# A change to a kernel

A Trainium2 kernel in Tile for eight cores. Each change is traced through the code before it is run; then its result is given, and at the end why.

## The inputs

From the reference program:

~~~python
kernel_name = 'mk_xattn_seq_d2_seqx_r8_6352cd'
~~~

The reference program's inputs, by name, type and shape, before any split over the cores:

~~~text
x: bfloat16 [64, 128, 160]
ctx_2048: bfloat16 [64, 77, 256]
fside_S_0: bfloat16 [128]
L0_xattn_a1_wq: bfloat16 [160, 1280]
L0_xattn_a1_wk: bfloat16 [160, 1280]
L0_xattn_a1_wv: bfloat16 [160, 1280]
L0_xattn_a1_wo: bfloat16 [1280, 160]
L0_xattn_a1_bo: bfloat16 [160]
L0_xattn_a2_wq: bfloat16 [160, 1280]
L0_xattn_a2_wk: bfloat16 [256, 1280]
L0_xattn_a2_wv: bfloat16 [256, 1280]
L0_xattn_a2_wo: bfloat16 [1280, 160]
L0_xattn_a2_bo: bfloat16 [160]
L0_xattn_ff_w1: bfloat16 [160, 1280]
L0_xattn_ff_b1: bfloat16 [1280]
L0_xattn_ff_w2: bfloat16 [640, 160]
L0_xattn_ff_b2: bfloat16 [160]
L0_xattn_ln1_g: bfloat16 [160]
L0_xattn_ln1_b: bfloat16 [160]
L0_xattn_ln2_g: bfloat16 [160]
L0_xattn_ln2_b: bfloat16 [160]
L0_xattn_ln3_g: bfloat16 [160]
L0_xattn_ln3_b: bfloat16 [160]
L1_xattn_W_q: bfloat16 [160, 160]
L1_xattn_W_k: bfloat16 [256, 160]
L1_xattn_W_v: bfloat16 [256, 160]
L1_xattn_W_k_ip: bfloat16 [256, 160]
L1_xattn_W_v_ip: bfloat16 [256, 160]
L1_xattn_W_out: bfloat16 [160, 160]
L1_xattn_b_out: bfloat16 [160]
~~~

## The kernel

This version passes the check below.

~~~python
import numpy as np
import concourse.bass as bass
import concourse.tile as tile
from concourse import mybir
BF = mybir.dt.bfloat16
F32 = mybir.dt.float32
AF = mybir.ActivationFunctionType
OP = mybir.AluOpType
AX = mybir.AxisListType
NB = 8
H = 20
C = 160
T = 77
TT = 73
def input_shard_spec():
    return {
        "x": (("core_a", "core_b", "hbm"), None, None),
        "ctx_2048": (("core_a", "core_b", "hbm"), None, None),
    }
def _consts():
    p = np.arange(128)
    c = np.zeros((128, 352), np.float32)
    for f in range(4):
        c[:, f] = ((p // 8) % 4) == f
    for h in range(H):
        c[:, 4 + h] = (p // 8) == h
        c[:, 24 + h] = (16 + (p % 32) // 8) == h
    col = np.arange(C)
    c[:80, 44:204] = (p[:80, None] // 4) == (col[None, :] // 8)
    c[:, 204:332] = np.eye(128)
    c[:, 332:352] = (p[:, None] % 32) == np.arange(H)[None, :]
    return c
class _Engine:
    def __init__(self, eng, name, sch):
        self.eng, self.name, self.sch = eng, name, sch
    def __getattr__(self, op):
        f = getattr(self.eng, op)
        def call(*a, **kw):
            out = kw.get("out", a[0] if a else None)
            ins = [v for v in list(a[1:]) + list(kw.values()) if hasattr(v, "shape") and hasattr(v, "dtype")]
            self.sch.note(self.name, op, out, ins, kw)
            return f(*a, **kw)
        return call
class _Engines:
    def __init__(self, nc, sch):
        self.nc = nc
        self.tensor = _Engine(nc.tensor, "pe", sch)
        self.vector = _Engine(nc.vector, "v", sch)
        self.scalar = _Engine(nc.scalar, "a", sch)
        self.gpsimd = _Engine(nc.gpsimd, "p", sch)
        self.sync = nc.sync
def _cols(ap):
    n = 1
    for d in ap.shape[1:]:
        n *= d
    return n
class Sched:
    def __init__(self):
        self.free = {"pe": 0.0, "a": 0.0, "v": 0.0, "p": 0.0}
        self.rows = [0.0] * 4
        self.streams = []
        self.t, self.last = 0.0, None
        self.banks, self.bank_free = [], {}
        self.kind = False
        self.filler = None
        self.count = {}
        self.wrote, self.piece = None, False
    def hop(self, src, dst):
        if not src or src == dst:
            return 127.0 if src and src != "pe" else 0.0
        return 200.0 if src == "pe" else 230.0 if dst == "pe" else 135.0
    def note(self, eng, op, out, ins, kw):
        n = max([_cols(x) for x in ins + [out]]) if out is not None else 0
        t0 = self.free[eng]
        if self.last != eng or self.piece:
            t0 = max(t0, self.t + self.hop(self.last, eng))
        self.piece = False
        if eng == "pe":
            rows, n = ins[0].shape[0], _cols(out)
            tick = int(t0 // TICK)
            c = max(26.0, n * 0.513 + 2) if self.count.get(tick - 1, 0) >= 3060 else max(30.0, n * 0.833)
            self.count[tick] = self.count.get(tick, 0) + n * rows / 128.0
            if kw.get("tile_position") is not None and rows < 128:
                c = c * (0.82 if c < n * 0.8 else 1.0) + 38
                g = range(kw["tile_position"][0] // 32, (kw["tile_position"][0] + rows) // 32)
            else:
                g = range(4)
            t0 = max([t0] + [self.rows[i] for i in g])
            for i in g:
                self.rows[i] = t0 + c
            self.cost = c * len(g) / 4.0
            self.free["pe"] = t0 + (c if len(g) == 4 else 16)
            self.t = max(self.rows)
            self.last, self.wrote = eng, None
            return
        if eng == "a":
            c = 55 + 0.833 * n + (38 if n <= 80 else 0)
            for key in ("bias", "scale"):
                if hasattr(kw.get(key), "shape"):
                    c += 94 if n > 80 else 47
        elif eng == "v":
            psum = any(x.dtype == F32 and "bank" in str(x.tensor.name) for x in ins)
            if op == "reciprocal":
                c = 70 + 5.4 * _cols(out)
            elif op in ("tensor_tensor", "tensor_reduce", "scalar_tensor_tensor", "bn_stats", "reduce_sum") or psum:
                c = 65 + 1.04 * n
            else:
                c = 65 + 0.5 * n
            for key in ("scalar", "scalar1", "scalar2"):
                if hasattr(kw.get(key), "shape"):
                    c += 61
        elif op == "memset":
            c = 40.0
        else:
            wide = ins and ins[0].dtype == F32
            c = 70 + (1.15 if op == "tensor_copy" else 4.3 if op == "tensor_scalar" else 2.3 if wide else 1.87) * n
        if eng == "pe":
            c *= 0.5
        self.cost = c
        if eng != "pe" and self.last == eng and any(str(x.tensor.name) == self.wrote for x in ins):
            t0 += 127
        self.wrote = str(out.tensor.name) if out is not None else None
        self.free[eng] = self.t = t0 + c
        self.last = eng
    def spawn(self, gen, rank, at=None):
        e = {"gen": gen, "ready": self.t if at is None else at, "need": 0, "eng": "v", "order": rank, "done": False, "n": 0, "join": [], "last": None}
        self.streams.append(e)
        self.step(e, first=True)
        return e
    def step(self, e, first=False):
        saved = (self.t, self.last)
        e["n"] += 1
        self.t, self.last = e["ready"], None if first else e["last"]
        self.t = max(self.t, e.get("start", 0))
        self.piece = True
        try:
            w = next(e["gen"])
        except StopIteration:
            e["done"] = True
            self.streams.remove(e)
            w = 0
        e["acc"] = max(e.get("acc", 0), self.t)
        e["ready"], e["last"], e["join"] = e["acc"], self.last, []
        if isinstance(w, tuple):
            w, e["ready"] = w
            e["last"] = self.last if e["ready"] == self.t else "pe"
        if isinstance(w, list):
            e["join"], e["need"], e["eng"] = w, 0, "v"
        elif isinstance(w, str) and w[0].isdigit():
            e["need"], e["eng"], e["cons"] = int(w[0]), "pe", "any" if w[1] == "*" else w[1]
        else:
            e["need"], e["eng"] = 0, w or "v"
        if first:
            self.t, self.last = saved
    def noise(self, a, b):
        v = (int(a * 10 + 20) * 7919 + b * 104729 + SEED * 15485863) & 0xffffffff
        v = (v * 2654435761 + 12345) & 0xffffffff
        v ^= v >> 15
        return ((v * 2246822519) & 0xffffffff) / 4294967296.0
    def at(self, eng):
        return min(self.free["a"], self.free["v"]) if eng == "any" else self.free[eng]
    def start(self, e):
        if any(not j["done"] for j in e["join"]):
            return None
        t = max([e["ready"]] + [j["ready"] for j in e["join"]])
        if e["need"]:
            if len(self.banks) < e["need"]:
                return None
            t = max(t, sorted(self.bank_free[b] for b in self.banks)[e["need"] - 1])
        return t + self.hop(e["last"], e["eng"])
    def run(self):
        while self.streams:
            best = None
            for e in self.streams:
                t = self.start(e)
                if t is None:
                    continue
                k = max(t, self.at(e["eng"]))
                if e["need"]:
                    k = max(k, self.at(e["cons"]) - LEAD)
                key = (k + JITTER * self.noise(e["order"], e["n"]), e["order"])
                if best is None or key < best[0]:
                    best = (key, e, t)
            assert best, "no stream can go on"
            if TRACE is not None:
                e0 = best[1]
                r0 = max([e0["ready"]] + [j["ready"] for j in e0["join"]])
                TRACE.append((best[2], e0["order"], e0["gen"].__name__, e0["eng"], best[2] - r0, max(0, self.at(e0["eng"]) - best[2]), e0["need"], e0["gen"].gi_frame.f_lineno if not e0["gen"].gi_yieldfrom else e0["gen"].gi_yieldfrom.gi_frame.f_lineno))
            _, e, t = best
            if e["eng"] == "pe" and self.filler:
                self.filler(t)
            e["start"] = t - self.hop(e["last"], e["eng"])
            e["ready"] = e["start"]
            self.step(e)
class K:
    def __init__(self, tc, ins, outs, wp, ap, pp):
        self.sch = Sched()
        self.tc, self.nc, self.ins, self.outs = tc, _Engines(tc.nc, self.sch), ins, outs
        self.wp, self.ap_, self.pp = wp, ap, pp
        self.kept, self.bank, self.held = {}, [], {}
        for i in range(8):
            t = pp.tile([128, 512], F32, name="bank%d" % i)
            self.sch.banks.append(i)
            self.sch.bank_free[i] = 0.0
            self.bank.append(t)
    def wt(self, shape, dt, name):
        return self.wp.tile(shape, dt, name=name)
    def lt(self, lane, name, shape, dt):
        key = "%s_%s" % (name, lane)
        if key not in self.kept:
            self.kept[key] = self.ap_.tile(shape, dt, name=key)
        return self.kept[key]
    def sm(self, dt=F32):
        t = min(self.sch.banks, key=lambda b: self.sch.bank_free[b])
        self.sch.banks.remove(t)
        ap = self.bank[t][:]
        if dt != F32:
            ap = ap.bitcast(dt)
        self.held[id(ap)] = (t, ap)
        return ap
    def free(self, *aps):
        for ap in aps:
            t, _ = self.held.pop(id(ap))
            self.sch.banks.append(t)
            self.sch.bank_free[t] = self.sch.t + 100
    def act(self, out, in_, func, **kw):
        kind = func == AF.Gelu
        if kind != self.sch.kind:
            self.sch.kind = kind
            self.sch.free["a"] += 1283
            if not kind:
                self.nc.nc.scalar.preload_act_table_set("natural_log_exp_and_others")
        self.nc.scalar.activation(out, in_, func, **kw)
    def lighter(self, n):
        f, t = self.sch.free, self.sch.t
        return "a" if max(f["a"], t) + 0.833 * n <= max(f["v"], t) + 1.04 * n + BIAS else "v"
    def spare(self, n):
        f, t = self.sch.free, self.sch.t
        a = max(f["a"], t) + 0.833 * n + 55
        return a < max(f["v"], t) + 1.04 * n + 65 + BIAS and max(f["p"], a) < max(f["v"], t) + POOL_SLACK
    def ev(self, e, out, in_):
        if e == "any":
            e = self.lighter(_cols(out))
        if e == "a":
            self.nc.scalar.activation(out, in_, AF.Copy)
        else:
            self.nc.vector.tensor_copy(out, in_)
    def filler(self, t):
        sch = self.sch
        if not sch.banks:
            return
        t0 = sch.free["pe"]
        n = int((t - t0 - 60) / 275)
        if n <= 0:
            return
        b = min(sch.banks, key=lambda b: sch.bank_free[b])
        if sch.bank_free[b] > t0:
            return
        keep = (sch.t, sch.last)
        sch.t, sch.last = t0, "pe"
        while t - sch.free["pe"] > FILL_GAP:
            tick = int(sch.free["pe"] // TICK)
            have, part = sch.count.get(tick, 0), (sch.free["pe"] / TICK) % 1.0
            if have >= FILL * part:
                sch.free["pe"] = min(t, sch.free["pe"] + 150)
                continue
            self.nc.tensor.matmul(self.bank[b][:], lhsT=self.idt[:], rhs=self.wq1[0][:, 0:512], start=True, stop=True)
        sch.t, sch.last = keep
    def load(self):
        nc, ins = self.nc, self.ins
        S, G = nc.sync, nc.nc.gpsimd
        tab = nc.nc.inline_tensor(_consts(), name="ktab")
        self.cst = self.wt([128, 352], F32, "cst")
        self.x = self.wt([128, NB, C], BF, "xin")
        self.y = self.x
        vec = self.wt([32, C], BF, "vec")
        nc.vector.memset(vec[:], 0.0)
        self.lnb = self.wt([128, 3], F32, "lnb")
        nc.vector.memset(self.lnb[:, 2:3], 0.5 * 17 * float(np.log(2.0)) + float(np.log(0.5 * 8.0 ** 0.5)))
        nc.vector.memset(self.lnb[:, 0:1], 0.5 * 17 * float(np.log(2.0)))
        nc.vector.memset(self.lnb[:, 1:2], 1e-5)
        self.ones = self.wt([128, 1], BF, "ones")
        nc.vector.memset(self.ones[:], 1.0)
        S.dma_start(out=self.x[:, 0:4, :], in_=ins["x"][0:4].rearrange("b p f -> p b f"))
        S.dma_start(out=self.cst[:], in_=tab[:, :])
        for i, n in enumerate(["ln1_g", "ln1_b", "ln2_g", "ln2_b", "ln3_g", "ln3_b"]):
            G.dma_start(out=vec[i:i + 1, :], in_=ins["L0_xattn_" + n].unsqueeze(0))
        def proj(n):
            w = ins[n]
            m = self.wt([128, 1280], BF, n + "m")
            t = self.wt([128, 1280], BF, n + "t")
            S.dma_start(out=m[:], in_=w[0:128, :])
            return m, t
        def tails(n, t):
            for g in range(4):
                S.dma_start(out=t[32 * g:32 * g + 32, :], in_=ins[n][128:160, :])
        def whole(n, k, width=C):
            t = self.wt([128, k, width], BF, n + "w")
            S.dma_start(out=t[:], in_=ins[n].rearrange("(c p) n -> p c n", p=128))
            return t
        def full(n):
            m, t = proj(n)
            S.dma_start(out=t[:], in_=ins[n][128:160, :].unsqueeze(0).to_broadcast([4, 32, 1280]))
            return m, t
        self.wq1 = full("L0_xattn_a1_wq")
        self.wk1 = full("L0_xattn_a1_wk")
        self.wv1 = full("L0_xattn_a1_wv")
        S.dma_start(out=self.x[:, 4:8, :], in_=ins["x"][4:8].rearrange("b p f -> p b f"))
        self.vec2 = vec2 = self.wt([32, 128], BF, "vec2")
        nc.vector.memset(vec2[:], 0.0)
        S.dma_start(out=vec2[0:10, :], in_=ins["L0_xattn_ff_b1"].rearrange("(c p) -> c p", p=128))
        S.dma_start(out=vec2[10:11, :], in_=ins["fside_S_0"].unsqueeze(0))
        self.ctx = self.P1("l1")[0:T].rearrange("p j n -> p (j n)")[:, 0:NB * 256].rearrange("p (b f) -> p b f", f=256)
        S.dma_start(out=self.ctx, in_=ins["ctx_2048"].rearrange("b t f -> t b f"))
        self.bb = self.wt([128, 4, C], BF, "bb")
        for i, n in enumerate(["L0_xattn_a1_bo", "L0_xattn_a2_bo", "L0_xattn_ff_b2", "L1_xattn_b_out"]):
            S.dma_start(out=self.bb[:, i, :], in_=ins[n].unsqueeze(0).to_broadcast([128, C]))
        self.wo1 = whole("L0_xattn_a1_wo", 10)
        self.wk2 = whole("L0_xattn_a2_wk", 2, 1280)
        self.wv2 = whole("L0_xattn_a2_wv", 2, 1280)
        self.wq2 = full("L0_xattn_a2_wq")
        self.wo2 = whole("L0_xattn_a2_wo", 10)
        self.ipc = self.wt([32, 256], BF, "ipc")
        S.dma_start(out=self.ipc[:], in_=ins["ctx_2048"][:, TT:T, :])
        self.Wki = whole("L1_xattn_W_k_ip", 2)
        self.Wvi = whole("L1_xattn_W_v_ip", 2)
        self.w1 = full("L0_xattn_ff_w1")
        self.w2 = whole("L0_xattn_ff_w2", 5)
        self.Wk = whole("L1_xattn_W_k", 2)
        self.Wv = whole("L1_xattn_W_v", 2)
        def square(n):
            m = self.wt([128, 256], BF, n + "m")
            t = self.wt([32, 256], BF, n + "t")
            S.dma_start(out=m[:, 0:C], in_=ins[n][0:128, :])
            S.dma_start(out=t[:, 0:C], in_=ins[n][128:160, :])
            return m, t
        self.Wq = square("L1_xattn_W_q")
        self.Wo = square("L1_xattn_W_out")
        self.idt = self.wt([128, 128], BF, "idt")
        nc.vector.tensor_copy(self.idt[:], self.cst[:, 204:332])
        self.sel = self.wt([128, H], BF, "sel")
        nc.vector.tensor_copy(self.sel[:], self.cst[:, 332:352])
        self.vec = vec
        self.cols = self.wt([128, 64], F32, "cols")
        self.cols2 = self.wt([128, 32], F32, "cols2")
        self.xr = self.wt([128, NB, C], F32, "xr")
        self.ctxT = self.wt([128, 2, NB, T], BF, "ctxT")
    def P1(self, ln):
        return self.lt(ln, "P1", [128, 5, 512], BF)[:]
    def onehot(self, r, h, n):
        return self.sel[r:r + 32, h:h + 1].to_broadcast([32, n])
    def param_cols(self):
        nc = self.nc
        yield "1v"
        ps = self.sm(BF)
        nc.tensor.transpose(ps[:, 0:32], self.vec[:, 0:128], self.idt[0:32, 0:32])
        for g in range(4):
            nc.tensor.transpose(ps[32 * g:32 * g + 32, 32:64], self.vec[:, 128:160], self.idt[0:32, 0:32], tile_position=(0, 32 * g))
        yield "v"
        nc.vector.tensor_copy(self.cols[:], ps[:, 0:64])
        self.free(ps)
    def more_cols(self):
        nc = self.nc
        yield "1v"
        ps = self.sm(BF)
        nc.tensor.transpose(ps[:, 0:32], self.vec2[:, :], self.idt[0:32, 0:32])
        yield "v"
        nc.vector.tensor_copy(self.cols2[:], ps[:, 0:32])
        self.free(ps)
    def ctx_all(self):
        nc = self.nc
        for k in range(2):
            for b0 in range(0, NB, 4):
                yield "1v"
                ps = self.sm(BF)
                for i in range(4):
                    nc.tensor.transpose(ps[:, i * 80:i * 80 + T], self.ctx[:, b0 + i, 128 * k:128 * k + 128], self.idt[0:T, 0:T])
                yield "v"
                nc.vector.tensor_copy(
                    self.ctxT[:, k, b0:b0 + 4, :],
                    ps[:, 0:320].rearrange("p (b t) -> p b t", t=80)[:, :, 0:T])
                self.free(ps)
    def ip_all(self):
        nc = self.nc
        sq = self.lt("l0", "tmp", [128, 256], F32)[0:32, :]
        ss = self.lt(0, "ipss", [32, 4], F32)
        self.ipnT = self.wt([128, 2, 32], BF, "ipnT")
        self.kip = self.wt([128, 2, NB, H, 4], BF, "kip")
        self.vip = self.wt([80, NB, C], BF, "vip")
        yield "p"
        for w in (*self.Wq, *self.Wo):
            rep = w[:, 128:160].unsqueeze(1)
            nc.gpsimd.tensor_copy(
                w[:, 160:256].rearrange("p (g k) -> p g k", g=3),
                rep.to_broadcast([rep.shape[0], 3, 32]))
        yield "v"
        nc.vector.tensor_tensor(out=sq[:], in0=self.ipc[:], in1=self.ipc[:], op=OP.mult)
        nc.vector.reduce_sum(ss[:, 0:1], sq[:], axis=AX.X)
        nc.vector.tensor_scalar(out=ss[:, 1:2], in0=ss[:, 0:1], scalar1=1e-24, scalar2=None, op0=OP.max)
        yield "a"
        self.act(ss[:, 1:2], ss[:, 1:2], AF.Ln, scale=2.0 ** 17)
        self.act(ss[:, 2:3], ss[:, 1:2], AF.Exp, scale=-0.5, bias=self.lnb[0:32, 0:1])
        yield "v"
        ipn = self.lt(0, "ipn", [32, 256], BF)
        nc.vector.tensor_scalar(out=ipn[:], in0=self.ipc[:], scalar1=ss[:, 2:3], scalar2=None, op0=OP.mult)
        ipT = self.lt(0, "ipT", [128, 2, 32], BF)
        yield "1v"
        ps = self.sm(BF)
        for k in range(2):
            nc.tensor.transpose(ps[:, 32 * k:32 * k + 32], self.ipc[:, 128 * k:128 * k + 128], self.idt[0:32, 0:32])
            nc.tensor.transpose(ps[:, 64 + 32 * k:96 + 32 * k], ipn[:, 128 * k:128 * k + 128], self.idt[0:32, 0:32])
        yield "v"
        nc.vector.tensor_copy(ipT[:], ps[:, 0:64].rearrange("p (k n) -> p k n", k=2))
        nc.vector.tensor_copy(self.ipnT[:], ps[:, 64:128].rearrange("p (k n) -> p k n", k=2))
        self.free(ps)
        for m in range(2):
            yield "1v"
            ps = self.sm()
            n = 128 if m == 0 else 32
            for k in range(2):
                nc.tensor.matmul(ps[0:n, 0:32], lhsT=self.Wki[:, k, 128 * m:128 * m + n], rhs=ipT[:, k, :], start=(k == 0), stop=(k == 1))
            yield "a"
            kk = self.lt(0, "ipk", [128, 2, 32], BF)
            self.ev("a", kk[0:n, m, :], ps[0:n, 0:32])
            self.free(ps)
            for b in range(NB):
                yield "p"
                nc.gpsimd.tensor_tensor(
                    out=self.kip[0:n, m, b],
                    in0=kk[0:n, m, 4 * b:4 * b + 4].unsqueeze(1).to_broadcast([n, H, 4]),
                    in1=self.cst[0:n, 4 + 20 * m:24 + 20 * m].unsqueeze(2).to_broadcast([n, H, 4]), op=OP.mult)
        ipR = self.P1("l0").rearrange("p j n -> p (j n)")[:, 0:1280].rearrange("p (k b h n) -> p k b h n", k=2, b=NB, n=4)
        for k in range(2):
            yield "p"
            nc.gpsimd.tensor_copy(
                ipR[:, k], ipT[:, k, :].rearrange("p (b n) -> p b n", n=4).unsqueeze(2).to_broadcast([128, NB, H, 4]))
        for b0, n in ((0, 3), (3, 3), (6, 2)):
            yield "1v"
            ps = self.sm()
            for b in range(b0, b0 + n):
                o = ps[0:80, (b - b0) * C:(b - b0) * C + C]
                for k in range(2):
                    nc.tensor.matmul(o, lhsT=ipR[:, k, b].rearrange("p h n -> p (h n)"), rhs=self.Wvi[:, k, :], start=(k == 0), stop=(k == 1))
            yield "v"
            nc.vector.tensor_tensor(
                out=self.vip[:, b0:b0 + n, :], in0=ps[0:80, 0:n * C].rearrange("p (b c) -> p b c", c=C),
                in1=self.cst[0:80, 44:204].unsqueeze(1).to_broadcast([80, n, C]), op=OP.mult)
            self.free(ps)
    def ctx_attn2(self, b, ln):
        nc = self.nc
        kT = self.kT2(ln)
        yield [self.setup[1]]
        yield "2*"
        pss = [self.sm(), self.sm()]
        for g in range(2):
            for i in range(5):
                for k in range(2):
                    c = (5 * g + i) * 128
                    nc.tensor.matmul(pss[g][:, i * 80:i * 80 + T], lhsT=self.wk2[:, k, c:c + 128],
                                     rhs=self.ctxT[:, k, b, :], start=(i == 0 and k == 0), stop=(k == 1), skip_group_check=True)
        t = self.sch.t
        for g in range(2):
            yield "any", t
            self.ev("any", kT[:, 5 * g:5 * g + 5, :], pss[g][:, 0:400].rearrange("p (c t) -> p c t", t=80)[:, :, 0:T])
            self.free(pss[g])
        V = self.V(ln)
        yield "3*"
        cs = ((0, 512), (512, 512), (1024, 256))
        pss = [self.sm() for _ in cs]
        for ps, (c, n) in zip(pss, cs):
            for k in range(2):
                nc.tensor.matmul(ps[0:T, 0:n], lhsT=self.ctxT[:, k, b, :], rhs=self.wv2[:, k, c:c + n], start=(k == 0), stop=(k == 1))
        t = self.sch.t
        for j, (ps, (c, n)) in enumerate(zip(pss, cs)):
            yield "any", t
            self.ev("any", V[0:T, c // 64:(c + n) // 64, 0:64], ps[0:T, 0:n].rearrange("p (h d) -> p h d", d=64))
            self.free(ps)
    def V(self, ln):
        return self.lt(ln, "V", [128, H, 65], BF)
    def QK(self, ln):
        return self.lt(ln, "QK", [128, 20, 128], BF)
    def kT2(self, ln):
        return self.QK(ln)[:, 10:20, :].rearrange("p c t -> p (c t)")[:, 0:10 * T].rearrange("p (c t) -> p c t", t=T)
    def ctx_l1(self, b, ln):
        nc = self.nc
        yield [self.setup[2]]
        yield "1a"
        ps = self.sm()
        for m in range(2):
            for k in range(2):
                w = self.Wk[:, k, 0:128] if m == 0 else self.Wk[:, k, 128:160]
                n = 128 if m == 0 else 32
                nc.tensor.matmul(ps[0:n, m * 128:m * 128 + TT], lhsT=w, rhs=self.ctxT[:, k, b, 0:TT], start=(k == 0), stop=(k == 1))
        Km, Kt, Vx, M = self.l1_ctx(ln)
        ks = self.lt(ln, "ks", [128, 2, TT], BF)
        yield "a"
        self.ev("a", ks[:, 0, :], ps[:, 0:TT])
        self.ev("a", ks[0:32, 1, :], ps[0:32, 128:128 + TT])
        self.free(ps)
        yield "p"
        for dst, n, m in ((Km, 128, 0), (Kt, 32, 1)):
            nc.gpsimd.tensor_tensor(
                out=dst[0:n], in0=ks[0:n, m, :].unsqueeze(1).to_broadcast([n, 4, TT]),
                in1=self.cst[0:n, 0:4].unsqueeze(2).to_broadcast([n, 4, TT]), op=OP.mult)
        yield "1a"
        ps = self.sm()
        for k in range(2):
            nc.tensor.matmul(ps[0:TT, 0:C], lhsT=self.ctxT[:, k, b, 0:TT], rhs=self.Wv[:, k, :], start=(k == 0), stop=(k == 1))
        for k in range(2):
            nc.tensor.matmul(ps[0:TT, 160:164], lhsT=self.ctxT[:, k, b, 0:TT], rhs=self.ipnT[:, k, 4 * b:4 * b + 4], start=(k == 0), stop=(k == 1))
        for k in range(2):
            nc.tensor.matmul(ps[0:TT, 256:256 + TT], lhsT=self.ctxT[:, k, b, 0:TT], rhs=self.ctxT[:, k, b, 0:TT], start=(k == 0), stop=(k == 1))
        yield "a"
        self.ev("a", Vx[:, :, 0:8], ps[0:TT, 0:C].rearrange("p (h d) -> p h d", d=8))
        self.ev("a", M[:], ps[0:TT, 256:256 + TT])
        yield "v"
        nc.vector.tensor_copy(Vx[:, :, 9:13], ps[0:TT, 160:164].unsqueeze(1).to_broadcast([TT, H, 4]))
        self.free(ps)
    def l1_ctx(self, ln):
        new = "Vx_%s" % ln not in self.kept
        r = (self.lt(ln, "Km", [128, 4, TT], BF), self.lt(ln, "Kt", [32, 4, TT], BF),
             self.lt(ln, "Vx", [TT, H, 13], BF), self.lt(ln, "M", [TT, TT], BF))
        if new:
            self.nc.gpsimd.memset(r[2][:, :, 8:9], 1.0)
        return r
    def ln_T(self, x, li, ln, nT, b):
        nc = self.nc
        yield "v"
        st = self.lt(ln, "st", [128, 6], F32)
        mv = self.lt(ln, "mv", [128, 4], F32)
        nc.vector.bn_stats(out=st[:], in_=x)
        yield "v"
        nc.vector.bn_aggr(out=mv[:, 0:2], in_=st[:])
        yield "a"
        self.act(mv[:, 2:3], mv[:, 1:2], AF.Ln, bias=self.lnb[:, 1:2])
        yield "a"
        self.act(mv[:, 2:3], mv[:, 2:3], AF.Exp, scale=-0.5)
        yield "v"
        nh = self.lt(ln, "nh", [128, 256], BF)
        nc.vector.tensor_scalar(out=nh[:, 0:128], in0=x[:, 0:128], scalar1=mv[:, 0:1], scalar2=mv[:, 2:3], op0=OP.subtract, op1=OP.mult)
        nc.vector.tensor_scalar(out=nh[:, 128:256].rearrange("p (g k) -> p g k", g=4), in0=x[:, 128:160].unsqueeze(1).to_broadcast([128, 4, 32]),
                                scalar1=mv[:, 0:1], scalar2=mv[:, 2:3], op0=OP.subtract, op1=OP.mult)
        yield [self.setup[0]]
        yield "1v"
        ps = self.sm(BF)
        for m in range(2):
            nc.tensor.transpose(ps[:, m * 128:m * 128 + 128], nh[:, m * 128:m * 128 + 128], self.idt[:])
        yield "v"
        for m in range(2):
            g = 32 * m + 2 * li
            nc.vector.tensor_scalar(out=nT[:, m, :], in0=ps[:, m * 128:m * 128 + 128],
                                    scalar1=self.cols[:, g:g + 1], scalar2=self.cols[:, g + 1:g + 2], op0=OP.mult, op1=OP.add)
        self.free(ps)
        nc.gpsimd.tensor_tensor(out=self.xr[:, b, :], in0=x, in1=self.bb[:, li, :], op=OP.add)
    def proj_T(self, banks, nT, chunks, mains=True, tails=True, n=128):
        nc = self.nc
        if mains:
            for o, cs in zip(banks, chunks):
                for i, (w, c) in enumerate(cs):
                    nc.tensor.matmul(o[:, i * n:i * n + n], lhsT=w[0][:, c:c + 128], rhs=nT[:, 0, :], start=(i == 0), stop=False, skip_group_check=True)
        if tails:
            for i in range(4):
                for j, (o, cs) in enumerate(zip(banks, chunks)):
                    if i < len(cs):
                        w, c = cs[i]
                        g = 32 * (j % 4)
                        nc.tensor.matmul(o[:, i * n:i * n + n], lhsT=w[1][g:g + 32, c:c + 128], rhs=nT[g:g + 32, 1, :], start=False, stop=True,
                                         tile_position=(g, 0), skip_group_check=True)
    def neg_max_T(self, nm, ln):
        nc = self.nc
        yield "1v"
        ps = self.sm(BF)
        for g in range(4):
            nc.tensor.transpose(ps[32 * g:32 * g + 32, 0:128], nm[:, :], self.idt[:], tile_position=(0, 32 * g))
        o = self.lt(ln, "nmT", [128, 128], BF)
        yield "v"
        nc.vector.tensor_copy(o[:], ps[:, 0:128])
        self.free(ps)
        return o
    def nm_tile(self, ln):
        new = "nm_%s" % ln not in self.kept
        nm = self.lt(ln, "nm", [128, 32], BF)
        if new:
            self.nc.gpsimd.memset(nm[:, H:32], 0.0)
        return nm
    def pT_L0(self, qT, kT, nk, ln):
        nc = self.nc
        nm = self.nm_tile(ln)
        wd, per = (128, 4) if nk == 128 else (80, 5)
        for c0 in range(0, 10, per):
            yield "2v"
            n = min(per, 10 - c0)
            pss = [self.sm(), self.sm()]
            for i in range(n):
                for par in range(2):
                    r, c = 64 * par, c0 + i
                    nc.tensor.matmul(pss[par][:, i * wd:i * wd + nk], lhsT=qT[r:r + 64, c, :], rhs=kT[r:r + 64, c, :],
                                     start=True, stop=True, tile_position=(r, 0))
            t0 = self.sch.t
            for par in range(2):
                yield "v", t0
                nc.vector.tensor_reduce(
                    out=nm[:, 2 * c0:2 * c0 + 2 * n].rearrange("p (i j) -> p j i", j=2)[:, par, :],
                    in_=pss[par][:, 0:n * wd].rearrange("p (i k) -> p i k", k=wd)[:, :, 0:nk], axis=AX.X, op=OP.max, negate=True)
                self.free(pss[par])
        nmT = yield from self.neg_max_T(nm, ln)
        P = self.lt(ln, "P", [128, H, 128], BF)
        for ts in SPLIT_ST:
            yield "%da" % (2 * len(ts))
            pss = {t: [self.sm(), self.sm()] for t in ts}
            n = 4 if ts[0] < 2 else 2
            for t in ts:
                for i in range(n):
                    for par in range(2):
                        r, c = 64 * par, 4 * t + i
                        nc.tensor.matmul(pss[t][par][0:nk, i * 128:i * 128 + 128], lhsT=kT[r:r + 64, c, :], rhs=qT[r:r + 64, c, :],
                                         start=(i == 0), stop=False, tile_position=(r, 0), skip_group_check=True)
            for i in range(n):
                for t in ts:
                    for par in range(2):
                        r, h = 64 * par + 32 * (t % 2), 8 * t + 2 * i + par
                        nc.tensor.matmul(pss[t][par][0:nk, i * 128:i * 128 + 128], lhsT=self.onehot(r, h, nk), rhs=nmT[r:r + 32, :],
                                         start=False, stop=True, tile_position=(r, 0), skip_group_check=True)
            t0 = self.sch.t
            for t in ts:
                for par in range(2):
                    yield "a", t0
                    self.act(P[0:nk, 8 * t + n * par:8 * t + n * par + n, :], pss[t][par][0:nk, 0:n * 128].rearrange("p (i q) -> p i q", q=128), AF.Exp, scale=0.125)
                    self.free(pss[t][par])
        return P
    def slot(self, h):
        return h - h % 8 + (h % 2) * (4 if h < 16 else 2) + (h % 8) // 2
    def attn_out(self, P, nk, wo, ln, b, before=None):
        nc = self.nc
        V = self.V(ln)
        O = self.lt(ln, "O", [128, H, 64], BF)
        rl = self.lt(ln, "rl", [128, H], F32)
        fork = self.sch.t
        for h0, n in ((0, 7), (7, 7), (14, 6)):
            yield "1*", fork
            ps = self.sm()
            for k in range(n):
                h = h0 + k
                nc.tensor.matmul(ps[:, k * 65:k * 65 + 65], lhsT=P[0:nk, self.slot(h), :], rhs=V[0:nk, h, :], start=True, stop=True)
            t = self.sch.t
            if h0 == 14 and before:
                before()
            v = ps[:, 0:65 * n].rearrange("p (h e) -> p h e", e=65)
            rr = rl[:, h0:h0 + n].unsqueeze(2)
            o = O[:, h0:h0 + n, :]
            yield "v", t
            nc.vector.reciprocal(rr, v[:, :, 64:65])
            if self.spare(64 * n):
                yield "a", t
                self.ev("a", o, v[:, :, 0:64])
                self.free(ps)
                yield "p", self.sch.t
                nc.gpsimd.tensor_tensor(out=o, in0=o, in1=rr.to_broadcast([128, n, 64]), op=OP.mult)
            else:
                nc.vector.tensor_tensor(out=o, in0=v[:, :, 0:64], in1=rr.to_broadcast([128, n, 64]), op=OP.mult)
                self.free(ps)
        Of = O[:].rearrange("p h d -> p (h d)")
        OT = self.QK(ln)[:, 0:10, :]
        yield "2v"
        pss = []
        for c0, n in ((0, 7), (7, 3)):
            ps = self.sm(BF)
            for c in range(n):
                nc.tensor.transpose(ps[:, c * 128:c * 128 + 128], Of[:, (c0 + c) * 128:(c0 + c) * 128 + 128], self.idt[:])
            pss.append(ps)
        t = self.sch.t
        for ps, (c0, n) in zip(pss, ((0, 7), (7, 3))):
            yield "v", t
            nc.vector.tensor_copy(OT[:, c0:c0 + n, :].rearrange("p c q -> p (c q)"), ps[:, 0:128 * n])
            self.free(ps)
        yield "1v"
        ps = self.sm()
        for c in range(10):
            nc.tensor.matmul(ps[:, 0:C], lhsT=OT[:, c, :], rhs=wo[:, c, :], start=(c == 0), stop=(c == 9))
        yield "v"
        nc.vector.tensor_tensor(out=self.xr[:, b, :], in0=ps[:, 0:C], in1=self.xr[:, b, :], op=OP.add)
        self.free(ps)
    def attn(self, b, ln, nT3):
        nc = self.nc
        new = "V_%s" % ln not in self.kept
        V, QK = self.V(ln), self.QK(ln)
        if new:
            nc.gpsimd.memset(V[:, :, 64:65], 1.0)
        nT = self.lt(ln, "nT", [128, 2, 128], BF)
        yield from self.ln_T(self.x[:, b, :], 0, ln, nT, b)
        cs = [(self.wq1 if c < 10 else self.wk1, (c % 10) * 128) for c in range(20)]
        for j0 in range(0, 4, SPLIT_QK):
            yield "%d*" % SPLIT_QK
            pss = [self.sm() for _ in range(SPLIT_QK)]
            self.proj_T(pss, nT, [cs[4 * j:4 * j + 4] for j in range(j0, j0 + SPLIT_QK)])
            t = self.sch.t
            for j in range(SPLIT_QK):
                yield "any", t
                self.ev("any", QK[:, 4 * (j0 + j):4 * (j0 + j) + 4, :].rearrange("p c q -> p (c q)"), pss[j])
                self.free(pss[j])
        yield "4*"
        pss = [self.sm() for _ in range(4)]
        self.proj_T(pss[0:1], nT, [cs[16:20]], tails=False)
        vt = [(pss[1][:, 0:256], 1024, 256), (pss[2], 0, 512), (pss[3], 512, 512)]
        for o, c, n in vt:
            nc.tensor.matmul(o, lhsT=nT[:, 0, :], rhs=self.wv1[0][:, c:c + n], start=True, stop=False, skip_group_check=True)
        for g, (o, c, n) in enumerate(vt):
            r = 32 * g + 32
            nc.tensor.matmul(o, lhsT=nT[r:r + 32, 1, :], rhs=self.wv1[1][r:r + 32, c:c + n], start=False, stop=True, tile_position=(r, 0), skip_group_check=True)
        self.proj_T(pss[0:1], nT, [cs[16:20]], mains=False)
        t = self.sch.t
        yield "any", t
        self.ev("any", QK[:, 16:20, :].rearrange("p c q -> p (c q)"), pss[0])
        self.free(pss[0])
        for g, (o, c, n) in enumerate(vt):
            yield "any", t
            self.ev("any", V[:, c // 64:(c + n) // 64, 0:64], o.rearrange("p (h d) -> p h d", d=64))
            self.free(pss[g + 1])
        P = yield from self.pT_L0(QK[:, 0:10, :], QK[:, 10:20, :], 128, ln)
        ctx = []
        yield from self.attn_out(P, 128, self.wo1, ln, b, lambda: ctx.append(self.sch.spawn(self.ctx_attn2(b, ln), b)))
        yield from self.ln_T(self.xr[:, b, :], 1, ln, nT, b)
        cs = [(self.wq2, c * 128) for c in range(10)]
        yield "3*"
        pss = [self.sm() for _ in range(3)]
        self.proj_T(pss, nT, [cs[0:4], cs[4:8], cs[8:10]])
        t = self.sch.t
        for j in range(3):
            n = min(4, 10 - 4 * j)
            yield "any", t
            self.ev("any", QK[:, 4 * j:4 * j + n, :].rearrange("p c q -> p (c q)"), pss[j][:, 0:128 * n])
            self.free(pss[j])
        yield ctx
        P = yield from self.pT_L0(QK[:, 0:10, :], self.kT2(ln), T, ln)
        yield from self.attn_out(P, T, self.wo2, ln, b)
        yield from self.ln_T(self.xr[:, b, :], 2, ln, nT3, b)
    def ff(self, bs, nT):
        nc = self.nc
        yield [self.setup[3]]
        N = 128 * len(bs)
        per = 512 // N
        gT = self.lt("f", "gT", [128, 5, 128 * max(GROUPS)], BF)[:, :, 0:N]
        hT = gT
        cs = [(self.w1, c * 128) for c in range(10)]
        nb = -(-5 // per)
        yield "%da" % nb
        pss = [self.sm() for _ in range(nb)]
        self.proj_T(pss, nT, [cs[5 + per * j:min(10, 5 + per * j + per)] for j in range(nb)], n=N)
        yield "a"
        for c in range(5):
            self.act(gT[:, c, :], pss[c // per][:, (c % per) * N:(c % per) * N + N], AF.Gelu, bias=self.cols2[:, 5 + c:6 + c])
        self.free(*pss)
        yield "%dv" % nb
        pss = [self.sm() for _ in range(nb)]
        self.proj_T(pss, nT, [cs[per * j:min(5, per * j + per)] for j in range(nb)], n=N)
        for c in range(5):
            yield "v"
            nc.vector.scalar_tensor_tensor(out=hT[:, c, :], in0=pss[c // per][:, (c % per) * N:(c % per) * N + N], scalar=self.cols2[:, c:c + 1],
                                           in1=gT[:, c, :], op0=OP.add, op1=OP.mult)
            if c == 4 or (c + 1) % per == 0:
                self.free(pss[c // per])
        for i, b in enumerate(bs):
            yield "1v"
            ps = self.sm()
            for c in range(5):
                nc.tensor.matmul(ps[:, 0:C], lhsT=hT[:, c, i * 128:i * 128 + 128], rhs=self.w2[:, c, :], start=(c == 0), stop=(c == 4))
            yield "v"
            nc.vector.tensor_tensor(out=self.xr[:, b, :], in0=ps[:, 0:C], in1=self.xr[:, b, :], op=OP.add)
            self.free(ps)
            self.ready_l1(b)
    def l1(self, b, ln):
        nc = self.nc
        ctx = self.sch.spawn(self.ctx_l1(b, ln), b + L1_RANK)
        Km, Kt, Vx, M = self.l1_ctx(ln)
        kip = [self.kip[:, 0, b].rearrange("p h n -> p (h n)"), self.kip[0:32, 1, b].rearrange("p h n -> p (h n)")]
        vip = self.vip[:, b, :]
        x = self.xr[:, b, :]
        sc = 8.0 ** -0.5
        yield "p"
        xb = self.lt(ln, "xb", [128, C], BF)
        nc.gpsimd.tensor_copy(xb[:], x)
        nc.gpsimd.tensor_tensor(out=x, in0=x, in1=self.bb[:, 3, :], op=OP.add)
        xT = yield from self.transpose160(xb, "xT", ln)
        yield "1*"
        ps = self.sm()
        for m in range(2):
            o = ps[:, m * 128:m * 128 + 128]
            nc.tensor.matmul(o, lhsT=self.Wq[0][:, m * 128:m * 128 + 128], rhs=xT[:, 0, :], start=True, stop=False)
            nc.tensor.matmul(o, lhsT=self.Wq[1][:, m * 128:m * 128 + 128], rhs=xT[0:32, 1, :], start=False, stop=True)
        yield "any"
        qT = self.lt(ln, "qT", [128, 2, 128], BF)
        self.ev("any", qT[:].rearrange("p m q -> p (m q)"), ps[:, 0:256])
        self.free(ps)
        yield [ctx]
        nm = self.nm_tile(ln)
        gr = [(32 * (j % 4), j // 4, (Km, Kt)[j // 4]) for j in range(5)]
        for js in SPLIT_L1S:
            yield "%dv" % len(js)
            pss = {j: self.sm() for j in js}
            for j in js:
                r, m, kk = gr[j]
                nc.tensor.matmul(pss[j][:, 0:4 * TT], lhsT=qT[r:r + 32, m, :], rhs=kk[r:r + 32].rearrange("p f t -> p (f t)"),
                                 start=True, stop=True, tile_position=(r, 0))
            t = self.sch.t
            for j in js:
                yield "v", t
                nc.vector.tensor_reduce(out=nm[:, 4 * j:4 * j + 4],
                                        in_=pss[j][:, 0:4 * TT].rearrange("p (f t) -> p f t", f=4), axis=AX.X, op=OP.max, negate=True)
                self.free(pss[j])
        nmT = yield from self.neg_max_T(nm, ln)
        P = self.P1(ln)[0:TT]
        for js in SPLIT_L1ST:
            yield "%da" % len(js)
            pss = {j: self.sm() for j in js}
            for f in range(4):
                for j in js:
                    r, m, kk = gr[j]
                    nc.tensor.matmul(pss[j][0:TT, f * 128:f * 128 + 128], lhsT=kk[r:r + 32, f, :], rhs=qT[r:r + 32, m, :],
                                     start=(f == 0), stop=False, tile_position=(r, 0), skip_group_check=True)
            for f in range(4):
                for j in js:
                    r, m, kk = gr[j]
                    nc.tensor.matmul(pss[j][0:TT, f * 128:f * 128 + 128], lhsT=self.onehot(r, 4 * j + f, TT), rhs=nmT[r:r + 32, :],
                                     start=False, stop=True, tile_position=(r, 0), skip_group_check=True)
            t = self.sch.t
            for j in js:
                yield "a", t
                self.act(P[:, j, :], pss[j][0:TT, :], AF.Exp, scale=sc)
                self.free(pss[j])
        pv = self.lt(ln, "pv", [128, H, 13], F32)
        for js in SPLIT_MP:
            yield "%dv" % (len(js) + (js[0] == 0))
            if js[0] == 0:
                pp = self.sm()
                for h in range(H):
                    nc.tensor.matmul(pp[:, h * 13:h * 13 + 13], lhsT=P[:, h // 4, (h % 4) * 128:(h % 4) * 128 + 128], rhs=Vx[:, h, :], start=True, stop=True)
            pss = [self.sm() for _ in js]
            for j, ps in zip(js, pss):
                nc.tensor.matmul(ps[0:TT, :], lhsT=M[:, :], rhs=P[:, j, :], start=True, stop=True)
            t = self.sch.t
            if js[0] == 0:
                yield "any", t
                self.ev("any", pv[:].rearrange("p h e -> p (h e)"), pp[:, 0:260])
                self.free(pp)
            for j, ps in zip(js, pss):
                yield "any", t
                if self.spare(512):
                    Z = self.lt(ln, "tmp", [128, 256], F32)[0:TT, :].bitcast(BF)
                    self.ev("a", Z, ps[0:TT, :])
                    self.free(ps)
                    yield "p", self.sch.t
                    nc.gpsimd.tensor_tensor(out=P[:, j, :], in0=Z, in1=P[:, j, :], op=OP.mult)
                else:
                    nc.vector.tensor_tensor(out=P[:, j, :], in0=ps[0:TT, :], in1=P[:, j, :], op=OP.mult)
                    self.free(ps)
        w = self.lt(ln, "w", [128, 8, H], F32)
        zs = self.lt(ln, "zs", [128, 100], F32)
        yield "1v"
        ps = self.sm()
        nc.tensor.matmul(ps[:, 20:100], lhsT=qT[:, 0, :], rhs=kip[0], start=True, stop=False)
        nc.tensor.matmul(ps[:, 20:100], lhsT=qT[0:32, 1, :], rhs=kip[1], start=False, stop=True)
        for h in range(H):
            nc.tensor.matmul(ps[:, h:1 + h], lhsT=P[:, h // 4, (h % 4) * 128:(h % 4) * 128 + 128], rhs=self.ones[0:TT, 0:1], start=True, stop=True)
        yield "v"
        nc.vector.tensor_copy(zs[:], ps[:, 0:100])
        self.free(ps)
        txt = self.lt(ln, "tmp", [128, 256], F32)[:, 0:C]
        l = pv[:, :, 8:9].rearrange("p h o -> p (h o)")
        nc.vector.scalar_tensor_tensor(out=w[:, 1, :], in0=l, scalar=1e-24, in1=l, op0=OP.mult, op1=OP.mult)
        nc.vector.reciprocal(w[:, 0, :], l)
        yield "v"
        nc.vector.tensor_tensor(out=w[:, 1, :], in0=zs[:, 0:20], in1=w[:, 1, :], op=OP.max)
        t = self.sch.t
        yield "p", t
        nc.gpsimd.tensor_tensor(out=txt.rearrange("p (h d) -> p h d", d=8), in0=pv[:, :, 0:8],
                                in1=w[:, 0, :].unsqueeze(2).to_broadcast([128, H, 8]), op=OP.mult)
        yield "a", t
        self.act(w[:, 1, :], w[:, 1, :], AF.Ln, scale=2.0 ** 17)
        t = self.sch.t
        yield "a", t
        self.act(w[:, 2, :], w[:, 1, :], AF.Exp, scale=-0.5, bias=self.lnb[:, 2:3])
        t = self.sch.t
        yield "v", t
        fu = self.lt(ln, "tmp", [128, 256], F32)[:, C:240].rearrange("p (h n) -> p h n", n=4)
        nc.vector.tensor_tensor(out=fu, in0=pv[:, :, 9:13], in1=w[:, 2, :].unsqueeze(2).to_broadcast([128, H, 4]), op=OP.mult)
        t = self.sch.t
        yield "v", t
        nc.vector.tensor_tensor(out=fu, in0=fu, in1=zs[:, 20:100].rearrange("p (h n) -> p h n", n=4), op=OP.add)
        t = self.sch.t
        yield "v", t
        nc.vector.tensor_reduce(out=w[:, 4, :], in_=fu, axis=AX.X, op=OP.max)
        t = self.sch.t
        yield "v", t
        nc.vector.tensor_tensor(out=fu, in0=fu, in1=w[:, 4, :].unsqueeze(2).to_broadcast([128, H, 4]), op=OP.subtract)
        t = self.sch.t
        yield "a", t
        self.act(fu, fu, AF.Exp, scale=sc)
        t = self.sch.t
        yield "v", t
        nc.vector.reduce_sum(w[:, 5, :], fu, axis=AX.X)
        t = self.sch.t
        yield "v", t
        nc.vector.reciprocal(w[:, 6, :], w[:, 5, :])
        t = self.sch.t
        yield "v", t
        pip = self.lt(ln, "pip", [128, 80], BF)
        nc.vector.scalar_tensor_tensor(out=pip[:].rearrange("p (h n) -> p h n", n=4), in0=fu, scalar=self.cols2[:, 10:11],
                                       in1=w[:, 6, :].unsqueeze(2).to_broadcast([128, H, 4]), op0=OP.mult, op1=OP.mult)
        yield "1v"
        ps = self.sm(BF)
        nc.tensor.transpose(ps[0:80, 0:128], pip[:], self.idt[:])
        yield "v"
        pT = self.lt(ln, "pT", [80, 128], BF)
        nc.vector.tensor_copy(pT[:], ps[0:80, 0:128])
        self.free(ps)
        yield "1v"
        ps = self.sm()
        nc.tensor.matmul(ps[:, 0:C], lhsT=pT[:], rhs=vip, start=True, stop=True)
        yield "v"
        cb = self.lt(ln, "cb", [128, C], BF)
        nc.vector.tensor_tensor(out=cb[:], in0=ps[:, 0:C], in1=txt, op=OP.add)
        self.free(ps)
        cT = yield from self.transpose160(cb, "cT", ln)
        yield "1v"
        ps = self.sm()
        nc.tensor.matmul(ps[:, 0:C], lhsT=cT[:, 0, :], rhs=self.Wo[0][:, 0:C], start=True, stop=False)
        nc.tensor.matmul(ps[:, 0:C], lhsT=cT[0:32, 1, :], rhs=self.Wo[1][:, 0:C], start=False, stop=True)
        yield "v"
        nc.vector.tensor_tensor(out=self.y[:, b, :], in0=ps[:, 0:C], in1=x, op=OP.add)
        self.free(ps)
    def transpose160(self, t, tag, ln):
        nc = self.nc
        yield "1v"
        ps = self.sm(BF)
        nc.tensor.transpose(ps[:, 0:128], t[:, 0:128], self.idt[:])
        nc.tensor.transpose(ps[0:32, 128:256], t[:, 128:160], self.idt[:])
        o = self.lt(ln, tag, [128, 2, 128], BF)
        yield "v"
        nc.vector.tensor_copy(o[:, 0, :], ps[:, 0:128])
        nc.vector.tensor_copy(o[0:32, 1, :], ps[0:32, 128:256])
        self.free(ps)
        return o
    def gather(self, b):
        tc, nc = self.tc, self.nc
        every = self.lt((b // 2) % 2, "every", [128, 8, 2 * C], BF)
        mine = self.y[:, b:b + 2, :].rearrange("p b f -> p (b f)")
        with tc.collective(replica_groups=[list(range(8))], shared_outs=[every[:]], sems=1) as cc:
            (recv,) = cc.sems
            cc.remote_dma_broadcast_einops(every[:], mine, remote_sem=recv, repeat="R p f -> S p R f")
            cc.wait_inc(recv, 16, acquire=[every[:]])
        for r in range(8):
            nc.sync.dma_start(
                out=self.outs[0][8 * r + b:8 * r + b + 2].rearrange("b p f -> p b f"),
                in_=every[:, r, :].rearrange("p (b f) -> p b f", f=C))
    def all(self):
        sch = self.sch
        groups = [list(range(sum(GROUPS[:i]), sum(GROUPS[:i + 1]))) for i in range(len(GROUPS))]
        todo = list(range(NB))
        lanes = ["a%d" % i for i in range(ATTN_LANES)]
        l1_lanes = ["l%d" % i for i in range(L1_LANES)]
        l1_todo = []
        left = [len(g) for g in groups]
        def one(b, ln):
            g = [b in x for x in groups].index(True)
            nT = self.lt(g % 2, "nTf", [128, 2, 128 * max(GROUPS)], BF)
            i = b - groups[g][0]
            yield from self.attn(b, ln, nT[:, :, 128 * i:128 * i + 128])
            left[g] -= 1
            lanes.append(ln)
            go()
            if not left[g]:
                sch.spawn(self.ff(groups[g], nT[:, :, 0:128 * len(groups[g])]), groups[g][0])
        def last(b, ln):
            yield from self.l1(b, ln)
            self.finished.add(b)
            if b ^ 1 in self.finished:
                self.gather(b & ~1)
            l1_lanes.append(ln)
            go()
        def go():
            while todo and lanes:
                b = todo.pop(0)
                sch.spawn(one(b, lanes.pop(0)), b)
            while l1_todo and l1_lanes:
                b = l1_todo.pop(0)
                sch.spawn(last(b, l1_lanes.pop(0)), b + L1_RANK)
        def ready(b):
            l1_todo.append(b)
            go()
        self.ready_l1 = ready
        self.finished = set()
        self.setup = []
        self.setup.append(sch.spawn(self.param_cols(), -1))
        self.setup.append(sch.spawn(self.ctx_all(), 2.5, 8000))
        self.setup.append(sch.spawn(self.ip_all(), 5.5, 12000))
        self.setup.append(sch.spawn(self.more_cols(), 5.4, 12000))
        go()
        sch.filler = self.filler
        sch.run()
TRACE = None
SPLIT_QK = 2
SPLIT_ST = ((0,1),(2,))
SPLIT_L1S = ((0,1),(2,3),(4,))
SPLIT_L1ST = ((0,1,2,3),(4,))
SPLIT_MP = ((0,1,2),(3,4))
SEED = 996
JITTER = 0
TICK = 3413.3
FILL = 4500
FILL_GAP = 250
LEAD = 1200
BIAS = 200
GROUPS = (2,3,2,1)
L1_RANK = 2.5
POOL_SLACK = 1000
ATTN_LANES = 5
L1_LANES = 3
def kernel(tc, ins, outs):
    nc = tc.nc
    E = mybir.EngineType
    with tc.tile_pool(name="w", bufs=1) as wp, tc.tile_pool(name="a", bufs=1) as ap, \
            tc.tile_pool(name="ps", bufs=1, space=bass.MemoryType.PSUM) as pp:
        ins = {n: v[tuple(slice(None) for _ in v.shape)] for n, v in ins.items()}
        k = K(tc, ins, outs, wp, ap, pp)
        nc.scalar.preload_act_table_set("natural_log_exp_and_others")
        with tc.manual_schedule(engines={E.PE, E.Activation, E.DVE, E.Pool}):
            k.load()
            k.all()
~~~

## The check

Each version is built for the chip and then run in the instruction-level simulator with its race detector on. The run must end, and the outputs must be finite and agree with the reference within bounds. A version can fail by a data race, a semaphore race, a deadlock, NaN or inf, wrong values, a read of memory that it has not written, or a refusal by the build. The simulator fills memory that was never written with NaN and refuses most reads of bytes that still belong to an earlier tile. Tile gives a tile its slot at its first write; tiles of one tag take their slots in the order in which the code first writes them, while other ready work may be reordered; a deadlock over slots is found when the kernel is built.

## Change 1, to the kernel above

~~~diff
--- before.py
+++ after.py
@@ -200,8 +200,8 @@
         self.kept, self.bank, self.held = {}, [], {}
         for i in range(8):
             t = pp.tile([128, 512], F32, name="bank%d" % i)
-            self.sch.banks.append(i)
-            self.sch.bank_free[i] = 0.0
+            self.sch.banks += [i, i + 8]
+            self.sch.bank_free[i] = self.sch.bank_free[i + 8] = 0.0
             self.bank.append(t)
     def wt(self, shape, dt, name):
         return self.wp.tile(shape, dt, name=name)
@@ -213,7 +213,7 @@
     def sm(self, dt=F32):
         t = min(self.sch.banks, key=lambda b: self.sch.bank_free[b])
         self.sch.banks.remove(t)
-        ap = self.bank[t][:]
+        ap = self.bank[t % 8][:]
         if dt != F32:
             ap = ap.bitcast(dt)
         self.held[id(ap)] = (t, ap)
@@ -264,7 +264,7 @@
             if have >= FILL * part:
                 sch.free["pe"] = min(t, sch.free["pe"] + 150)
                 continue
-            self.nc.tensor.matmul(self.bank[b][:], lhsT=self.idt[:], rhs=self.wq1[0][:, 0:512], start=True, stop=True)
+            self.nc.tensor.matmul(self.bank[b % 8][:], lhsT=self.idt[:], rhs=self.wq1[0][:, 0:512], start=True, stop=True)
         sch.t, sch.last = keep
     def load(self):
         nc, ins = self.nc, self.ins
~~~

### Trace

1. The diff, hunk by hunk.
   - `K.__init__`: the free list becomes `[0, 8, 1, 9, ..., 7, 15]`, sixteen numbers, each with `bank_free` 0.0. `self.bank` still holds eight [128, 512] F32 tiles.
   - `sm`: number `t` returns `self.bank[t % 8][:]`, so `i` and `i + 8` name one 2 KiB bank.
   - `filler`: the dummy matmul writes `self.bank[b % 8]`.
   - Semaphores, tags, shapes and SBUF space are untouched.

2. Do indexing or bookkeeping break? `t % 8` lies in 0..7. `self.held[id(ap)] = (t, ap)` keeps each view alive, so twins have separate ids. `free` pops the right number and writes `bank_free[t]`, which exists for 0..15. Eight banks of 2 KiB still fill PSUM exactly. This closes.

3. Can both twins be out at once? `sm` takes `min(self.sch.banks, key=...)`. Ties go to the first in the list, and `remove(t)` removes only that number. From a fresh list the calls return 0, 8, 1, 9, 2, 10. Nothing checks whether the twin is held. `start` tests only `len(self.banks) < e["need"]`, now against sixteen. So both can be out.

4. First trips. `param_cols` takes 0 and frees it with a positive `bank_free`. The `ln_T` streams of five lanes then take single numbers from 8, 1, 9, 2, 10, in the order the scheduler visits them. The QK phase does `pss = [self.sm() for _ in range(SPLIT_QK)]` with `SPLIT_QK = 2`. After an even count of takes, the pair is a twin pair: after two takes it is 1 and 9, both physical bank 1. After an odd count it is 9 and 2, and the next taker gets 10, which is bank 2 again. The exact count depends on the simulated times. A four-bank take from the untouched list always contains a twin pair. Later the order follows `bank_free`, and nothing there keeps twins apart.

5. What does a twin pair do inside `proj_T`? Mains for j=0 write bank 1, columns 0..511. Mains for j=1 then write the same columns, the first with `start=(i == 0)`, which clears the bank's written bits. The first projection is lost. Tails follow: i=0, j=0 has `g = 0`, operands on partitions 0..31 and `tile_position=(0, 0)`; i=0, j=1 has `g = 32` and `tile_position=(32, 0)`. Both target `o[:, 0:128]` of one bank, back to back.

6. Does anything order those two tails? Both are on TensorE, so no semaphore separates them. The Trainium skill, on the PSUM page, says different row tiles may not access one bank at the same time and that software must synchronise them; such a pair raises the collision error at four or more fp32 columns. Here there are 128. The TensorE page says matmuls in different row groups run concurrently, starting about 4 ns apart. Start order and pc-ordered completion do not keep their writes out of the same cycle. Before the change, j=0 and j=1 had separate tiles, one row tile per bank. This suspicion stays open as a PSUM bank conflict.

7. Other places of the same form. `pT_L0` writes `pss[par]` at r=0 and r=64 alternately; a twin pair puts both row tiles in one bank. The V phase uses rows 32, 64 and 96 for three banks plus 0 for the fourth. `l1` uses r=0, 32, 64 and 96 over four banks in `SPLIT_L1ST`. Any twin pair within these takes meets the same conflict. There are eight batches with several such phases each, so avoiding every one is implausible.

8. Do accesses from different engines stay ordered? Both twins are views of the same tile, so a vector read and a PE write in one bank are tracked and serialised. That kind of conflict closes. The order kept is code order, however: stream A writes bank 2, yields, stream B writes through number 10, then A's `ev` reads B's data. `filler` also checks only `bank_free[b]` and can overwrite a held twin. Both give finite wrong values.

9. Is a deadlock created? More free numbers loosen `start`, and the waits that the shared banks add follow code order, so they close no cycle. NaN from a clobbered maximum feeding `Exp` is possible but needs a large difference.

10. Weighing: a pass is nearly excluded, since the twins share storage while both are live. Two faults follow from the same aliasing: unordered row-tile writes into one bank, and clobbered values. The conflict is met during the run at the tails or scores, while values are compared only at the end. The forecast is a PSUM bank conflict reported as a data race, with wrong values as the alternative if row tiles are treated as ordered by the queue.

Verdict before the run: it fails with a data race (chance of passing: 2 in 100).

### Result

The version failed with a data race.

~~~text
concourse.bass_interp.WorkerRaceCondition: Worker process crashed during simulation: 1 (exit code 1), 2 (exit code 1), 3 (exit code 1), 4 (exit code 1), 5 (exit code 1), 6 (exit code 1), 7 (exit code 1), 8 (exit code 1)
Worker 1 raised bass_rust.PsumBankConflict: PSUM bank conflict (core 0): PE WRITE(bank2_105) and the earlier PE WRITE(bank2_105) both use PSUM bank 2, partitions 0-31, and nothing orders them: the earlier instruction is PE instruction #60 and engine PE is only synchronized with PE instructions through #32. PSUM collision: two Tensor Engine matmuls from different row tiles (stationary operands at SBUF partitions 0 and 32, tiling mode 32x128) write the same PSUM bank quadrant (partitions 0-127 and 0-127) without ordering. The PE array runs different row tiles of one tiling mode concurrently; on  [cut]
Prior Instruction I-299 :  PE Matmult out=[dt.float32@bank2_105_set:[[512, 128], [1, 128]]] in=[dt.bfloat16@nT_a0_209_set+128:[[256, 32], [1, 128]], dt.bfloat16@L0_xattn_a1_wqt_133_set:[[1280, 32], [1, 128]]] start_tensor_calc=False stop_tensor_calc=True tile_size=(32, 128) tile_position=(0, 0) ldweights=False  layer=timed_kernel
Current Instruction I-300 :  PE Matmult out=[dt.float32@bank2_105_set:[[512, 128], [1, 128]]] in=[dt.bfloat16@nT_a0_209_set+8320:[[256, 32], [1, 128]], dt.bfloat16@L0_xattn_a1_wqt_133_set+41472:[[1280, 32], [1, 128]]] start_tensor_calc=False stop_tensor_calc=True tile_size=(32, 128) tile_position=(32, 0) ldweights=False  layer=timed_kernel
Prior Instruction Traceback:
File "kernel.py", line 1028, in kernel
k.all()
File "kernel.py", line 999, in all
sch.run()
File "kernel.py", line 194, in run
self.step(e)
File "kernel.py", line 137, in step
w = next(e
~~~

## Why change 1 failed

Another version passed the same check. Against the failing version:

~~~diff
--- before.py
+++ after.py
@@ -114,7 +114,9 @@
         else:
             wide = ins and ins[0].dtype == F32
             c = 70 + (1.15 if op == "tensor_copy" else 4.3 if op == "tensor_scalar" else 2.3 if wide else 1.87) * n
-        if eng == "pe":
+        if eng == "v":
+            c *= 0.5
+        if eng == "a":
             c *= 0.5
         self.cost = c
         if eng != "pe" and self.last == eng and any(str(x.tensor.name) == self.wrote for x in ins):
@@ -200,8 +202,8 @@
         self.kept, self.bank, self.held = {}, [], {}
         for i in range(8):
             t = pp.tile([128, 512], F32, name="bank%d" % i)
-            self.sch.banks += [i, i + 8]
-            self.sch.bank_free[i] = self.sch.bank_free[i + 8] = 0.0
+            self.sch.banks.append(i)
+            self.sch.bank_free[i] = 0.0
             self.bank.append(t)
     def wt(self, shape, dt, name):
         return self.wp.tile(shape, dt, name=name)
@@ -213,7 +215,7 @@
     def sm(self, dt=F32):
         t = min(self.sch.banks, key=lambda b: self.sch.bank_free[b])
         self.sch.banks.remove(t)
-        ap = self.bank[t % 8][:]
+        ap = self.bank[t][:]
         if dt != F32:
             ap = ap.bitcast(dt)
         self.held[id(ap)] = (t, ap)
@@ -264,7 +266,7 @@
             if have >= FILL * part:
                 sch.free["pe"] = min(t, sch.free["pe"] + 150)
                 continue
-            self.nc.tensor.matmul(self.bank[b % 8][:], lhsT=self.idt[:], rhs=self.wq1[0][:, 0:512], start=True, stop=True)
+            self.nc.tensor.matmul(self.bank[b][:], lhsT=self.idt[:], rhs=self.wq1[0][:, 0:512], start=True, stop=True)
         sch.t, sch.last = keep
     def load(self):
         nc, ins = self.nc, self.ins
~~~

Change 1 put `[i, i + 8]` in the free list, while `sm` hands out `self.bank[t % 8][:]`. Two numbers therefore name one PSUM bank, and nothing stops both being held. A projection phase took such a pair for its `pss`; with the first lane's operand `nT_a0` and the wqt tail weights, that is `attn`'s QK loop. In `proj_T` the tail for j=0 has `g = 0`, the next `g = 32`, both writing `o[:, 0:128]`. Here both are bank2: I-299 at `tile_position=(0, 0)`, I-300 at (32, 0). Both run on PE, so only queue order stands between them, which the message does not accept for different row tiles.

The rule is in the message and on the PSUM page of the Trainium skill: different row tiles may not write one bank at the same time, and software must synchronise them. In the passing kernel one number per bank gave each row tile in the phase its own bank.

The repair's `self.sch.banks.append(i)`, `self.bank[t][:]` and `self.bank[b][:]` restore exclusive ownership, which cures the fault. Its cost-scaling hunk does not bear on it.

A chip would be harmed: that page measured error 1004 at four or more fp32 columns per matmul, and these write 128. The aliased accumulation also overwrites values.

The trace in hindsight. The decisive steps are 5 and 6: consecutive tails at row tiles 0 and 32 in one bank, unordered on PE. The message prints exactly that pair.

Step 4 says that the lanes' `ln_T` streams take single numbers from 8, 1, 9, 2, 10. That starts from number 0 already freed with a larger `bank_free`, which the code supports. Its "after two takes" case gives 1 and 9, bank 1, only if `param_cols`' take of 0 is counted as one of the two. The result shows bank 2, so that example was not the one reached; the step had left the count open.

Step 7's "a twin pair puts both row tiles in one bank" holds for `pT_L0`, and "Any twin pair within these takes" holds for the V phase too: its three tails use row tiles 32, 64 and 96 and `proj_T`'s tails use 0, so all four differ.

The result settles the order doubt of step 6. The run stopped there, so the clobbered values of step 8 were never compared.

To carry over. When a change lets an allocator give one PSUM bank two names, check whether both can be held by matmuls at different row tiles of one tiling mode: queue order on TensorE does not keep their writes to the same PSUM bank quadrant apart.
